# A change to a kernel

A Trainium2 kernel in Tile. Each change is traced through the code before it is run; then its result is given, and at the end why.

## The inputs

From the reference program:

~~~python
kernel_name = 'mk_gnn_resnorm_d1_gnn_r8_8e77fd'
~~~

The reference program's inputs, by name, type and shape:

~~~text
x: float32 [12500, 128]
src: int32 [412500]
dst: int32 [412500]
edge_attr_64: float32 [412500, 64]
L0_gnn_Wn: float32 [128, 128]
L0_gnn_bn: float32 [128]
L0_gnn_Wq: float32 [128, 128]
L0_gnn_bq: float32 [128]
L0_gnn_Wk: float32 [128, 128]
L0_gnn_bk: float32 [128]
L0_gnn_Wv: float32 [128, 128]
L0_gnn_bv: float32 [128]
L0_gnn_We: float32 [64, 128]
L0_gnn_be: float32 [128]
L0_gnn_A1: float32 [384, 128]
L0_gnn_b1: float32 [128]
L0_gnn_A2: float32 [128, 8]
L0_gnn_b2: float32 [8]
L0_gnn_gamma: float32 [128]
L0_gnn_beta: float32 [128]
~~~

## The kernel

This version passes the check below. Parts that the changes do not touch are left out, as marked.

~~~python
from contextlib import ExitStack
import numpy as np
import concourse.bass as bass
import concourse.tile as tile
from concourse import bass_isa, mybir
from concourse._compat import with_exitstack
from concourse.masks import make_identity
FP = mybir.dt.float32
BF = mybir.dt.bfloat16
I32 = mybir.dt.int32
AF = mybir.ActivationFunctionType
ALU = mybir.AluOpType
AX = mybir.AxisListType
PSUM = bass.MemoryType.PSUM
DRAM = bass.MemoryType.DRAM
P = 128
D = 128
DE = 64
H = 8
EPS = 1e-5
SLOPE = 0.2
NB = 7
GT = 8
CG = 4
AHEAD = 5
BLKS = 5
XA = 3
SPAN = 42
NP = 3
CUTS = 0, 0.41, 0.732, 1
R = 4
WR = 260
class Plan:
    def __init__(self, n, e, nb, groups):
        self.n, self.e, self.nb, self.groups = n, e, nb, groups
        cut = [round(groups * c) for c in CUTS]
        self.parts = list(zip(cut[:-1], cut[1:]))
        self.tiles, self.lo, self.fill = [], [], []
        for g0, g1 in self.parts:
            tiles, lo, fill = [], [], []
            for b in range(nb):
                mean = (min(e, g1 * GT * P) - g0 * GT * P) * max(0, -(-(n - b) // nb)) / n
                t = -(-int(np.ceil(mean + 4.4 * mean**0.5)) // P)
                f = min(t, -(-int(t * P - mean + 4.5 * mean**0.5) // P))
                tiles.append(t)
                fill.append(f)
                lo.append((t - f) * P)
            self.tiles.append(tiles)
            self.fill.append(fill)
            self.lo.append(lo)
        self.cap = [max(t) * P for t in self.tiles]
        self.trash = GT * P
        self.rows = [nb * c + self.trash for c in self.cap]
    def bounds(self):
        out = []
        for p in range(NP):
            first = np.arange(self.nb + 1) * self.cap[p]
            lo = first + np.array(self.lo[p] + [0])
            end = first + np.array([t * P for t in self.tiles[p]] + [self.trash])
            out.append(np.stack([first, lo, end]))
        return np.array(out, np.float32)
def general(
    ctx, tc, n_edges, x, xT, src, dst, ea, WqT, WkT, WeT, Wv, Wn, A1, A2, bq, bk, be, bv, bn, b1,
    b2, gamma, beta, out,
):
    nc = tc.nc
    nb = x.shape[1]
    rows = P * nb
    T = src.shape[1]
    G = T // GT
    HALF = GT * P // 2
    const = ctx.enter_context(tc.tile_pool(name="gconst", bufs=1))
    dram = ctx.enter_context(tc.tile_pool(name="gdram", bufs=1, space=DRAM))
    tq = dram.tile([rows, D], FP, name="tq")
    tk = dram.tile([rows, D], FP, name="tk")
    tv = dram.tile([rows, D], FP, name="tv")
    acc = [dram.tile([rows + P, D], FP, name=f"acc{r}") for r in range(R)]
    srcI = const.tile([P, T], I32)
    nc.sync.dma_start(out=srcI, in_=src)
    nc.vector.tensor_scalar(srcI, srcI, rows - 1, None, op0=ALU.min)
    dstI = const.tile([P, T], I32)
    nc.sync.dma_start(out=dstI, in_=dst)
    ident = const.tile([P, P], FP)
    make_identity(nc, ident)
    below = const.tile([P, P], FP)
# ... lines 86 to 90 left out
    spare = const.tile([P, 1], FP)
    nc.gpsimd.iota(spare, pattern=[[0, 1]], base=rows, channel_multiplier=1,
                   allow_small_or_imprecise_dtypes=True)
    eps = const.tile([P, 1], FP)
    nc.vector.memset(eps, EPS)
    def row_bcast(ap, n, name):
        t = const.tile([P, n], FP, name=name)
        nc.scalar.dma_start(out=t, in_=ap.to_broadcast([P, n]))
        return t
# ... lines 100 to 102 left out
    A2s = const.tile([D, H], FP)
    nc.scalar.dma_start(out=A2s, in_=A2)
    We2 = const.tile([P, 2, D], FP)
    with tc.tile_pool(name="gprep", bufs=1) as prep, tc.tile_pool(
        name="gnodes", bufs=3
    ) as nodes, tc.tile_pool(name="gpprep", bufs=1, space=PSUM) as pprep, tc.tile_pool(
        name="gpnode", bufs=4, space=PSUM
    ) as pnode:
        zero = prep.tile([P, (nb + 1) * D], FP)
# ... lines 112 to 124 left out
        for g in range(nb // NB):
            xt = nodes.tile([D, NB, P], FP)
            nc.sync.dma_start(out=xt, in_=xT[:, g * NB : (g + 1) * NB, :])
            ns = nodes.tile([P, 4, NB, D], FP)
            for j in range(NB):
                pn = pnode.tile([P, 4 * D], FP)
# ... lines 131 to 141 left out
    srcF = const.tile([P, T], FP)
    nc.vector.tensor_copy(srcF, srcI)
    toSpare = const.tile([P, T], FP)
    nc.vector.tensor_scalar(toSpare, srcF, -1.0, spare, op0=ALU.mult, op1=ALU.add)
    def gather(to, table, idx, t):
        nc.gpsimd.indirect_dma_start(
            out=to, out_offset=None, in_=table[:, :],
            in_offset=bass.IndirectOffsetOnAxis(ap=idx[:, t : t + 1], axis=0),
        )
    S = const.tile([P, T], FP)
    with tc.tile_pool(name="gea", bufs=3) as eap, tc.tile_pool(
        name="ggath", bufs=3
    ) as gp, tc.tile_pool(name="ghid", bufs=4) as hp, tc.tile_pool(
        name="gph", bufs=5, space=PSUM
    ) as php, tc.tile_pool(name="gpsc", bufs=2, space=PSUM) as pscp:
        for c0 in range(0, G, CG):
            ng = min(CG, G - c0)
            nt = ng * GT
            eat = eap.tile([P, CG, HALF], FP)
            nc.sync.dma_start(out=eat[:, :ng, :], in_=ea[:, c0 : c0 + ng, :])
            psc = pscp.tile([P, CG * GT, H], FP)
            for gi in range(ng):
                t0 = (c0 + gi) * GT
                qg = gp.tile([P, GT, D], FP)
                kg = gp.tile([P, GT, D], FP)
# ... lines 167 to 169 left out
                for h in range(2):
                    ph = php.tile([D, HALF], FP)
# ... lines 172 to 178 left out
                    low = hp.tile([D, HALF], FP)
                    nc.scalar.activation(low, ph, AF.Copy, scale=SLOPE)
                    hm = hp.tile([D, HALF], FP)
# ... lines 182 to 187 left out
            z = hp.tile([P, CG * GT, H], FP)
# ... lines 189 to 192 left out
            zl = hp.tile([P, CG * GT, H], FP)
# ... lines 194 to 199 left out
    t0 = n_edges // P
# ... lines 201 to 205 left out
    mx = const.tile([P, 1], FP)
    nc.vector.tensor_reduce(mx, S, AX.X, ALU.max)
    mxa = const.tile([P, 1], FP)
    nc.gpsimd.partition_all_reduce(mxa, mx, P, bass_isa.ReduceOp.max)
    nmx = const.tile([P, 1], FP)
    nc.vector.tensor_scalar(nmx, mxa, -1.0 / H, None, op0=ALU.mult)
    sm = const.tile([P, 1], FP)
    nc.scalar.activation(S, S, AF.Exp, bias=nmx, scale=1.0 / H, accum_out=sm)
    sma = const.tile([P, 1], FP)
    nc.gpsimd.partition_all_reduce(sma, sm, P, bass_isa.ReduceOp.add)
    rs = const.tile([P, 1], FP)
    nc.vector.reciprocal(rs, sma)
    nc.vector.tensor_scalar(S, S, rs, None, op0=ALU.mult)
    with tc.tile_pool(name="gvg", bufs=3) as vp, tc.tile_pool(
        name="gsel", bufs=2 * GT + 2
    ) as sp, tc.tile_pool(name="gscr", bufs=2) as scrp, tc.tile_pool(
        name="gidx", bufs=3
    ) as ip, tc.tile_pool(name="gso", bufs=3) as op_, tc.tile_pool(
        name="gpT", bufs=4, space=PSUM
    ) as pTp, tc.tile_pool(name="gpo", bufs=4, space=PSUM) as pop:
        def front(g):
            vg = vp.tile([P, GT, D], FP)
            for i in range(GT):
                gather(vg[:, i, :], tv, dstI, g * GT + i)
            cnt = ip.tile([P, GT], FP)
            sels = []
            for q in range(GT // 4):
                pT = pTp.tile([P, 4, P], FP)
# ... lines 234 to 238 left out
                for i in range(4):
                    j = q * 4 + i
                    t = g * GT + j
                    sel = sp.tile([P, P], FP)
# ... lines 243 to 246 left out
                    scr = scrp.tile([P, P], FP)
# ... lines 248 to 253 left out
            mv = ip.tile([P, GT], FP)
# ... lines 255 to 257 left out
            idx = ip.tile([P, GT], I32)
            nc.vector.tensor_tensor(idx, mv, srcF[:, cols], op=ALU.add)
            return vg, sels, idx
        def back(g, vg, sels, idx):
            so = op_.tile([P, GT, D], FP)
            for q in range(GT // 4):
                po = pop.tile([P, 4, D], FP)
# ... lines 265 to 282 left out
    with tc.tile_pool(name="gfin", bufs=2) as fp, tc.tile_pool(name="gst", bufs=4) as stp:
        for g in range(nb // NB):
            bl = slice(g * NB, (g + 1) * NB)
            xs = fp.tile([P, NB, D], FP)
            nc.scalar.dma_start(out=xs, in_=x[:, bl, :])
            parts = fp.tile([P, R, NB, D], FP)
# ... lines 289 to 293 left out
            y = fp.tile([P, NB, D], FP)
            nc.vector.tensor_add(y, parts[:, 0, :, :], parts[:, 1, :, :])
            y2 = fp.tile([P, NB, D], FP)
# ... lines 297 to 299 left out
def first_layer(nc, prep, pprep, WqT, WkT, WeT, Wv, Wn, A1, bq, bk, be, bv, bn, b1):
    A1s = prep.tile([D, 3, D], FP)
    nc.sync.dma_start(out=A1s, in_=A1.rearrange("(s k) d -> k s d", k=D))
    wT = prep.tile([D, 2, D], FP)
    nc.sync.dma_start(out=wT[:, 0, :], in_=WqT)
    nc.sync.dma_start(out=wT[:, 1, :], in_=WkT)
    weT2 = prep.tile([D, 2, DE], FP)
    for h in range(2):
        nc.sync.dma_start(out=weT2[:, h, :], in_=WeT)
    cols = prep.tile([D, 3], FP)
    for i, b in enumerate((bq, bk, be)):
        nc.sync.dma_start(out=cols[:, i : i + 1], in_=b)
    W = prep.tile([D, 4, D], FP)
    nc.sync.dma_start(out=W[:, 2, :], in_=Wv)
    nc.sync.dma_start(out=W[:, 3, :], in_=Wn)
    bias = prep.tile([P, 4, D], FP)
# ... lines 316 to 318 left out
    b1_b = prep.tile([P, D], FP)
    nc.sync.dma_start(out=b1_b, in_=b1.to_broadcast([P, D]))
    pw = pprep.tile([P, 2, D], FP)
# ... lines 322 to 324 left out
    pe = pprep.tile([P, D], FP)
# ... lines 326 to 328 left out
    WeS = prep.tile([P, D], FP)
    nc.vector.tensor_copy(WeS, pe)
    pb = pprep.tile([P, D], FP)
# ... lines 332 to 338 left out
def two_norms(nc, fp, stp, y, xs, gamma_b, beta_b, eps, out):
    def stats(y):
        mv = stp.tile([P, NB, 2], FP)
        for j in range(NB):
            st = stp.tile([P, 6], FP)
            nc.vector.bn_stats(st, y[:, j, :])
            nc.vector.bn_aggr(mv[:, j, :], st)
        sd = stp.tile([P, NB], FP)
        nc.scalar.activation(sd, mv[:, :, 1], AF.Sqrt, bias=eps)
        rstd = stp.tile([P, NB], FP)
        nc.vector.reciprocal(rstd, sd)
        return mv, rstd
    def normed(to, y, mv, rstd):
        for j in range(NB):
            nc.vector.tensor_scalar(
                to[:, j, :], y[:, j, :], mv[:, j, 0:1], rstd[:, j : j + 1],
                op0=ALU.subtract, op1=ALU.mult,
            )
    def wide(b):
        return b.rearrange("p (o d) -> p o d", o=1).to_broadcast([P, NB, D])
    n1 = fp.tile([P, NB, D], FP)
# ... lines 360 to 363 left out
    o = fp.tile([P, NB, D], FP)
# ... lines 365 to 369 left out
):
    nc = tc.nc
    nb = plan.nb
    T = src.shape[1]
    G = T // GT
    NBK = nb + 1
    EG = GT * P
    const = ctx.enter_context(tc.tile_pool(name="const", bufs=1))
    dram = ctx.enter_context(tc.tile_pool(name="dram", bufs=1, space=DRAM))
    qtab = dram.tile([P, nb, 3 * D], BF, name="qtab")
    kvtab = dram.tile([nb * P, 6 * D], BF, name="kvtab")
    htab = dram.tile([P, nb, D], FP, name="htab")
    atab = [dram.tile([P, nb, D], FP, name=f"atab{p}") for p in range(NP)]
    rtab = [dram.tile([plan.rows[p], WR], FP, name=f"rtab{p}") for p in range(NP)]
    mark = dram.tile([NP, 1], FP, name="mark")
    dtab = dram.tile([G, EG], BF, name="dtab")
    stab = dram.tile([G, 1], I32, name="stab")
    ident = const.tile([P, P], FP)
    make_identity(nc, ident)
    identB = const.tile([P, P], BF)
    nc.vector.tensor_copy(identB, ident)
    onesF = const.tile([P, P], FP)
    nc.vector.memset(onesF, 1.0)
    iotaB = const.tile([P, P], BF)
    nc.gpsimd.iota(iotaB, pattern=[[1, P]], base=0, channel_multiplier=0,
                   allow_small_or_imprecise_dtypes=True)
    iotaP = const.tile([P, 1], FP)
    nc.gpsimd.iota(iotaP, pattern=[[0, 1]], base=0, channel_multiplier=1,
                   allow_small_or_imprecise_dtypes=True)
    eps = const.tile([P, 1], FP)
    nc.vector.memset(eps, EPS)
    def row_bcast(ap, n, name):
        t = const.tile([P, n], FP, name=name)
        nc.scalar.dma_start(out=t, in_=ap.to_broadcast([P, n]))
        return t
    gamma_b = row_bcast(gamma, D, "gamma_b")
    beta_b = row_bcast(beta, D, "beta_b")
    A2s = const.tile([D, 32], FP)
    nc.vector.memset(A2s, 0.0)
    nc.scalar.dma_start(out=A2s[:, :H], in_=A2)
    b2_c = const.tile([P, 1], FP)
    nc.vector.memset(b2_c, 0.0)
    headsum = const.tile([P, 4], FP)
# ... lines 413 to 417 left out
    empty = const.tile([P, fmax, WR], FP)
    nc.gpsimd.memset(empty, 0.0)
    nc.vector.memset(empty[:, :, 2 * D : 2 * D + 1], -1e30)
    def fill(p, n, engine):
        tiles, cap = plan.tiles[p], plan.cap[p]
        b = 0
        while b < nb:
            m = 1
            while m < n and b + m < nb and (tiles[b + m], plan.fill[p][b + m]) == (
                tiles[b], plan.fill[p][b]
            ):
                m += 1
            rows, f = tiles[b] * P, plan.fill[p][b]
            if f:
                yield lambda b=b, m=m, rows=rows, f=f: engine.dma_start(
                    out=rtab[p][b * cap : (b + m) * cap, :]
                    .rearrange("(b c) w -> b c w", b=m)[:, rows - f * P : rows, :]
                    .rearrange("b (p k) w -> p b (k w)", p=P),
                    in_=empty[:, :f, :]
                    .rearrange("p (o k) w -> p o (k w)", o=1)
                    .to_broadcast([P, m, f * WR]),
                )
            b += m
    WeS = const.tile([P, D], FP)
    with tc.tile_pool(name="prep", bufs=1) as prep, tc.tile_pool(
        name="nodes", bufs=2
    ) as nodes, tc.tile_pool(name="xt", bufs=XA + 1) as xp, tc.tile_pool(name="pprep", bufs=1, space=PSUM) as pprep, tc.tile_pool(
        name="pnode", bufs=4, space=PSUM
    ) as pnode:
        W, We_, bias = first_layer(
# ... lines 448 to 453 left out
        def load_x(g):
            if g < ng:
                xts[g] = xp.tile([D, NB, P], FP, name="xt")
                nc.sync.dma_start(out=xts[g], in_=xT[:, g * NB : (g + 1) * NB, :])
        for g in range(XA):
            load_x(g)
        for g in range(ng):
            bl = slice(g * NB, (g + 1) * NB)
            xt = xts.pop(g)
            ns = nodes.tile([P, NB, 4, D], FP)
            for j in range(NB):
                pn = pnode.tile([P, 4, D], FP)
# ... lines 466 to 469 left out
            sq = nodes.tile([P, NB, 3, D], BF)
            skv = nodes.tile([P, NB, 3, 2, D], BF)
            rest = ns[:, :, 0:3, :]
            for s in range(3):
                nc.scalar.activation(sq[:, :, s, :], rest[:, :, 0, :], AF.Copy)
                nc.scalar.activation(skv[:, :, s, :, :], rest[:, :, 1:3, :], AF.Copy)
                if s < 2:
                    less = nodes.tile([P, NB, 3, D], FP)
# ... lines 478 to 487 left out
            nc.sync.dma_start(
                out=qtab[:, bl, :], in_=sq.rearrange("p b s d -> p b (s d)")
            )
            nc.sync.dma_start(
                out=kvtab.rearrange("(p b) w -> p b w", p=P)[:, bl, :],
                in_=skv.rearrange("p b s t d -> p b (s t d)"),
            )
            for piece in fills[len(fills) * g // ng : len(fills) * (g + 1) // ng]:
                piece()
    bad = const.tile([P, 2 + 2 * NP], FP)
    blk = const.tile([P, T], BF)
    srcl = const.tile([P, T], BF)
    twin = const.tile([P, T], BF)
    start = const.tile([1, G], I32)
    nc.gpsimd.memset(twin, 0.0)
    with tc.tile_pool(name="tmp", bufs=2) as tmp:
        CH = 104
        chunks = [(g, min(g + CH, G)) for g in range(0, G, CH)]
        mm = const.tile([P, 2, len(chunks)], FP)
        nc.vector.memset(mm, 0.0)
        for c, (g0, g1) in enumerate(chunks):
            m = g1 - g0
            dI = tmp.tile([CH, EG], I32)
            nc.sync.dma_start(out=dI[:m, :], in_=dst_g[g0:g1, :])
            first = tmp.tile([CH, 1], FP)
            nc.vector.tensor_scalar(
                first[:m, :], dI[:m, 0:1], float(nb * P - SPAN - 1), 0.0,
                op0=ALU.min, op1=ALU.max,
            )
            dl = tmp.tile([CH, EG], BF)
            nc.vector.tensor_scalar(dl[:m, :], dI[:m, :], first[:m, :], None, op0=ALU.subtract)
            nc.sync.dma_start(out=dtab[g0:g1, :], in_=dl[:m, :])
            row = tmp.tile([CH, 1], I32)
            nc.vector.tensor_scalar(row[:m, :], first[:m, :], 3.0, None, op0=ALU.mult)
            nc.sync.dma_start(out=stab[g0:g1, :], in_=row[:m, :])
            nc.vector.tensor_reduce(mm[:m, 0, c : c + 1], dl[:m, :], AX.X, ALU.max)
            nc.vector.tensor_reduce(mm[:m, 1, c : c + 1], dl[:m, :], AX.X, ALU.min)
            ts = slice(g0 * GT, g1 * GT)
            sI = tmp.tile([P, CH * GT], I32)
            nc.sync.dma_start(out=sI[:, : m * GT], in_=src[:, ts])
            q = tmp.tile([P, CH * GT], FP)
            qm, sm = q[:, : m * GT], sI[:, : m * GT]
            nc.vector.tensor_scalar(
                qm, sm, 1.0 / nb, 0.5 / nb - 0.5, op0=ALU.mult, op1=ALU.add
            )
            nc.vector.tensor_scalar(qm, qm, 1.5 * 2.0**23, None, op0=ALU.add)
            nc.vector.tensor_scalar(qm, qm, 1.5 * 2.0**23, None, op0=ALU.subtract)
            nc.scalar.activation(srcl[:, ts], qm, AF.Copy)
            pad = tmp.tile([P, CH * GT], FP)
            nc.vector.tensor_scalar(
                pad[:, : m * GT], sm, nb * P - 0.5, float(nb), op0=ALU.is_gt, op1=ALU.mult
            )
            nc.vector.scalar_tensor_tensor(qm, qm, -float(nb), sm, op0=ALU.mult, op1=ALU.add)
            nc.vector.tensor_add(blk[:, ts], qm, pad[:, : m * GT])
            bg = blk[:, ts].rearrange("p (g t) -> p g t", t=GT)
            tg = twin[:, ts].rearrange("p (g t) -> p g t", t=GT)
            for d in range(1, GT):
                same = tmp.tile([P, CH, GT], BF)
                nc.vector.tensor_tensor(
                    same[:, :m, d:], bg[:, :, d:], bg[:, :, : GT - d], op=ALU.is_equal
                )
                nc.vector.tensor_add(tg[:, :, d:], tg[:, :, d:], same[:, :m, d:])
        lim = const.tile([P, 2], FP)
        for i, (op, most) in enumerate(((ALU.max, SPAN - 1.0), (ALU.min, 0.0))):
            nc.vector.tensor_reduce(lim[:, i : i + 1], mm[:, i, :], AX.X, op)
            sign = 1.0 if op == ALU.max else -1.0
            nc.vector.tensor_scalar(
                bad[:, i : i + 1], lim[:, i : i + 1], sign, -sign * most, op0=ALU.mult, op1=ALU.add
            )
        nc.sync.dma_start(out=start, in_=stab.rearrange("g o -> o g"))
    node = const.tile([P, 1], FP)
    nc.vector.tensor_scalar(node, iotaP, 1.0 / 3, -1.0 / 3, op0=ALU.mult, op1=ALU.add)
    nc.vector.tensor_scalar(node, node, 1.5 * 2.0**23, None, op0=ALU.add)
    nc.vector.tensor_scalar(node, node, 1.5 * 2.0**23, None, op0=ALU.subtract)
    spare = const.tile([P, 1], FP)
    nc.vector.tensor_scalar(
# ... lines 564 to 566 left out
    above = const.tile([P, P], BF)
    nc.gpsimd.memset(above, 1.0)
    nc.gpsimd.affine_select(
        out=above, in_=above, compare_op=ALU.is_gt, fill=0.0, base=0,
        pattern=[[1, P]], channel_multiplier=-1,
    )
    rest = const.tile([P, P], BF)
    nc.vector.tensor_scalar(rest, above, -1.0, 1.0, op0=ALU.mult, op1=ALU.add)
    work = ctx.enter_context(ExitStack())
    pool = lambda name, bufs, **k: work.enter_context(tc.tile_pool(name=name, bufs=bufs, **k))
    one = pool("one", 1)
    eap = pool("ea", 3)
    wp = pool("win", 2)
    kvp = pool("kvs", 3)
    lp = pool("plc", 2)
    ixp = pool("idx", 6)
    rp = pool("rec", 8)
    pkvp = pool("pkv", 1, space=PSUM)
    pcp = pool("pcn", 1, space=PSUM)
    bp = pool("blk", BLKS)
    qp = pool("qs", BLKS)
    slp = pool("sl", 7)
    rowp = pool("row", 2)
    hp = pool("hid", 2)
    op_ = pool("oht", 2)
    zp_ = pool("z", 1)
    scp = pool("sc", 3)
    selp = pool("sel", 2)
    srow = pool("srow", 3, space=DRAM)
    php = pool("ph", 2, space=PSUM)
    pscp = pool("psc", 1, space=PSUM)
    psmp = pool("psm", 1, space=PSUM)
    paccp = pool("pacc", 1, space=PSUM)
    def make(p):
        g0, g1 = plan.parts[p]
        nxt = one.tile([P, NBK], FP, name="run")
        nc.sync.dma_start(out=nxt[0:1, :], in_=bounds[p, 0:1, :])
        pc = pcp.tile([P, NBK], FP, name="pc")
        nc.tensor.matmul(
            pc, onesF[0:1, :], nxt[0:1, :], start=True, stop=False, skip_group_check=True
        )
        data, ohds, ohs, few, ats, idxs = {}, {}, {}, {}, {}, {}
        def load(g):
            if g >= g1:
                return
            eat = eap.tile([P, EG // 2], FP)
            nc.sync.dma_start(out=eat, in_=ea[:, g, :])
            dstb = eap.tile([P, EG], BF)
            nc.sync.dma_start(out=dstb, in_=dtab[g : g + 1, :].to_broadcast([P, EG]))
            row = nc.values_load(
                start[0:1, g : g + 1], engines=[mybir.EngineType.SP],
                skip_runtime_bounds_check_because="starts are held within the table on the chip",
            )
            kvs = kvp.tile([P, 2 * D], BF)
            nc.sync.dma_start(
                out=kvs,
                in_=kvtab.rearrange("n (s w) -> (n s) w", s=3)[bass.ds(row, P), :],
            )
            data[g] = eat, dstb, kvs
        def onehots(g):
            if g >= g1:
                return
            oh = lp.tile([P, GT, NBK], BF)
            nc.vector.tensor_tensor(
                oh,
                blk[:, g * GT : (g + 1) * GT]
                .rearrange("p (t o) -> p t o", o=1).to_broadcast([P, GT, NBK]),
                iotaB[:, :NBK].rearrange("p (o b) -> p o b", o=1).to_broadcast([P, GT, NBK]),
                op=ALU.is_equal,
            )
            four = one.tile([P, GT // 2, NBK], BF, name="four")
            nc.vector.tensor_add(four, oh[:, : GT // 2, :], oh[:, GT // 2 :, :])
            few[g] = lp.tile([P, GT // 4, NBK], BF, name="few")
            nc.vector.tensor_add(few[g], four[:, : GT // 4, :], four[:, GT // 4 :, :])
            ohd = wp.tile([P, EG], BF)
            nc.vector.tensor_scalar(ohd, data[g][1], node, None, op0=ALU.is_equal)
            ohds[g], ohs[g] = ohd, oh
        def count(g, m):
            for i in range(GT // 4):
                nc.tensor.matmul(
                    pc, m, few[g][:, i, :], start=False, stop=False, skip_group_check=True
                )
        def before(g):
            if g >= g1:
                return
            count(g, above)
            ats[g] = one.tile([P, GT, NBK], FP, name="ats")
            nc.vector.tensor_tensor(
                ats[g],
                pc.rearrange("p (o b) -> p o b", o=1).to_broadcast([P, GT, NBK]), ohs.pop(g),
                op=ALU.mult,
            )
        def places(g):
            if g >= g1:
                return
            pos = lp.tile([P, GT], FP)
            nc.vector.tensor_reduce(pos, ats.pop(g), AX.X, ALU.add)
            idx = ixp.tile([P, GT], I32)
            nc.vector.scalar_tensor_tensor(
                idx, pos, float(plan.rows[p] - GT), twin[:, g * GT : (g + 1) * GT],
                op0=ALU.min, op1=ALU.add,
            )
            idxs[g] = idx
        def after(g):
            if g < g1:
                count(g, rest)
                few.pop(g)
        def rows(g, j):
            (eat, _, kvs), ohd = data[g], ohds[g]
            pk = pkvp.tile([P, 2, 2, 2 * D], FP, name="pkv")
            for h in range(2):
                for i in range(2):
                    t = h * (GT // 2) + j + i
                    nc.tensor.matmul(
                        pk[:, h, i, :], ohd[:, t * P : (t + 1) * P], kvs,
                        start=(i == 0), stop=False,
                    )
            for i in range(2):
                for h in range(2):
                    nc.tensor.matmul(
                        pk[:, h, i, :D],
                        eat[h * DE : (h + 1) * DE, (j + i) * P : (j + i + 1) * P],
                        WeS[h * DE : (h + 1) * DE, :], start=False, stop=(i == 1),
                    )
            return pk
        def evacuate(g, j, pk):
            rec = rp.tile([P, 2, 2, WR], FP)
            nc.scalar.activation(rec[:, :, :, : 2 * D], pk, AF.Copy)
            nc.scalar.activation(
                rec[:, :, :, 2 * D :],
                srcl[:, g * GT : (g + 1) * GT]
                .rearrange("p (h t o) -> p h t o", h=2, o=1)[:, :, j : j + 2, :]
                .to_broadcast([P, 2, 2, WR - 2 * D]),
                AF.Copy,
            )
            for h in range(2):
                for i in range(2):
                    t = h * (GT // 2) + j + i
                    nc.gpsimd.nop()
                    one_tile = nc.gpsimd.indirect_dma_start(
                        out=rtab[p][:, :],
                        out_offset=bass.IndirectOffsetOnAxis(ap=idxs[g][:, t : t + 1], axis=0),
                        in_=rec[:, h, i, :], in_offset=None,
                    ).ins
                    tc.declare_no_dep(one_tile, group=f"rows{p}", reason="rows of their own")
                    tc.add_to_no_dep_group(f"rows{p}", one_tile)
            return rec
        load(g0)
        load(g0 + 1)
        onehots(g0)
        before(g0)
        places(g0)
        after(g0)
        pk = None
        for g in range(g0, g1):
            if pk is not None:
                evacuate(g - 1, 2, pk)
                idxs.pop(g - 1)
            yield
            load(g + 2)
            pk = rows(g, 0)
            onehots(g + 1)
            yield
# ... lines 730 to 739 left out
            yield
        rec = evacuate(g1 - 1, 2, pk)
        nc.vector.memset(rec[:, :, :, 0:1], 0.0)
        nc.sync.dma_start(out=mark[p : p + 1, :], in_=rec[0:1, 0, 0, 0:1])
        runf = one.tile([P, NBK], FP, name="run")
        nc.vector.tensor_copy(runf, pc)
        for i in range(2):
            lim = one.tile([P, NBK], FP, name="lim")
            nc.sync.dma_start(
                out=lim, in_=bounds[p, i + 1 : i + 2, :].to_broadcast([P, NBK])
            )
            nc.vector.tensor_tensor(
                lim, lim if i == 0 else runf, runf if i == 0 else lim, op=ALU.subtract
            )
            nc.vector.tensor_reduce(bad[:, 2 + 2 * p + i : 3 + 2 * p + i], lim, AX.X, ALU.max)
    units = [(p, b) for p in range(NP) for b in range(nb) if plan.tiles[p][b]]
    NU = NP * nb
    ref = const.tile([P, NU + 1], FP)
    nc.vector.memset(ref, 3e38)
    sums = const.tile([P, NU], FP)
    nc.vector.memset(sums, 0.0)
    TM = max(max(t) for t in plan.tiles)
    last = [NU]
    state = {}
    def sums_of(p):
        bs = [b for b in range(nb) if plan.tiles[p][b]]
        plans, s0, first, ends = [], 2 * AHEAD, 0, []
        for b in bs:
            nt = plan.tiles[p][b]
            groups = []
            nk = 0
            for t0 in range(0, nt, 16):
                m = min(16, nt - t0)
                groups.append((t0, m, nk))
                nk += -(-m // 4)
            load_at = len(ends) if len(ends) < BLKS else ends[-BLKS] + 1
            s0 = max(s0, load_at + 10, first - 6 - 2 * (-(-min(16, nt) // 4) - 1))
            first = max(s0 + 2 * nk + 7, first + 2 * nk if ends else 0)
            ends.append(first + 2 * nk + 3)
            plans.append((b, nt, groups, nk, s0, load_at, first))
            s0 += 2 * nk
        steps = {}
        def do(step, fn, *args):
            steps.setdefault(max(step, 0), []).append((fn, args))
        def load(i):
            b, nt = plans[i][:2]
            cap = plan.cap[p]
            rt = bp.tile([P, TM, WR], FP)
            nc.sync.dma_start(
                out=rt[:, :nt, :],
                in_=rtab[p][b * cap : b * cap + nt * P, :].rearrange("(p t) w -> p t w", p=P),
            )
            qs = qp.tile([P, 3, D], BF)
            nc.sync.dma_start(out=qs.rearrange("p s d -> p (s d)"), in_=qtab[:, b, :])
            state[i] = dict(rt=rt, qs=qs, hm={}, oh={}, sel={})
        def turn(i):
            st, nt = state[i], plans[i][1]
            st["sl"] = slp.tile([P, TM], BF, name="sl")
            nc.vector.tensor_copy(st["sl"][:, :nt], st["rt"][:, :nt, 2 * D])
            st["pT"] = pscp.tile([P, 4 * P], FP, name="psc")
            nc.tensor.matmul(
                st["pT"][:nt, :P], st["sl"][:, :nt], identB, start=True, stop=True
            )
        def turned(i):
            st, nt = state[i], plans[i][1]
            st["slT"] = scp.tile([TM, P], BF, name="slT")
            nc.vector.tensor_copy(st["slT"][:nt, :], st.pop("pT")[:nt, :P])
        def put(i):
            st, nt = state[i], plans[i][1]
            st["row"] = srow.tile([TM, P], BF, name="row")
            nc.sync.dma_start(out=st["row"][:nt, :], in_=st.pop("slT")[:nt, :])
        def spread(i):
            st, nt = state[i], plans[i][1]
            st["rowB"] = rowp.tile([P, TM * P], BF, name="rowB")
            nc.sync.dma_start(
                out=st["rowB"][:, : nt * P],
                in_=st.pop("row")[:nt, :].rearrange("t e -> (t e)")[None, :]
                .to_broadcast([P, nt * P]),
            )
        def onehot(i, t0, n, k):
            st = state[i]
            st["oh"][k] = op_.tile([P, 4 * P], BF, name="ohT")
            nc.vector.tensor_scalar(
                st["oh"][k][:, : n * P], st["rowB"][:, t0 * P : (t0 + n) * P], iotaP, None,
                op0=ALU.is_equal,
            )
        def hidden(i, t0, c, n, k):
            st = state[i]
            oh = st["oh"].pop(k)
            ph = php.tile([D, 4 * P], FP, name="ph")
            for j in range(n):
                nc.tensor.matmul(
                    ph[:, j * P : (j + 1) * P], st["rt"][:, t0 + j, :D], ident,
                    is_transpose=True, start=(j == 0), stop=False,
                )
            for s in range(3):
                nc.tensor.matmul(
                    ph[:, : n * P], st["qs"][:, s, :], oh[:, : n * P], start=False, stop=(s == 2)
                )
            if c == 0:
                st["hm"][t0] = hp.tile([D, min(16, TM) * P], FP, name="hm")
            st["ph", k] = ph
        def sloped(i, t0, c, n, k):
            hm = state[i]["hm"][t0 - c][:, c * P : (c + n) * P]
            nc.scalar.activation(hm, state[i]["ph", k][:, : n * P], AF.Copy, scale=SLOPE)
        def leaky(i, t0, c, n, k):
            hm, ph = state[i]["hm"][t0 - c][:, c * P : (c + n) * P], state[i].pop(("ph", k))
            nc.vector.tensor_tensor(hm, ph[:, : n * P], hm, op=ALU.max)
        def slices(m):
            sw = -(-m // 4)
            return sw, [(j, min(sw, m - j)) for j in range(0, m, sw)]
        def scores(i, t0, m):
            st = state[i]
            sw, sl = slices(m)
            hm = st["hm"].pop(t0)
            psc = pscp.tile([P, 4 * P], FP, name="psc")
# ... lines 856 to 864 left out
        def biased(i):
            st = state[i]
            psc, pieces = st["z"]
            z = zp_.tile([P, 4 * P], FP, name="z")
            st["z"] = z, pieces
            for p0, p1, n in pieces:
                nc.scalar.activation(
                    z[p0:p1, : n * P], psc[p0:p1, : n * P], AF.Identity, bias=b2_c[p0:p1, :]
                )
        def leaky_scores(i):
            z, pieces = state[i]["z"]
            for p0, p1, n in pieces:
                zs = z[p0:p1, : n * P]
                nc.vector.scalar_tensor_tensor(zs, zs, SLOPE, zs, op0=ALU.mult, op1=ALU.max)
        def heads(i, t0, m):
            st = state[i]
            sw, sl = slices(m)
            if t0 == 0:
                st["psS"] = psmp.tile([P, 4 * P], FP, name="psm")
# ... lines 884 to 891 left out
        def maxima(i):
            st, nt = state[i], plans[i][1]
            st["S"] = scp.tile([P, TM], FP, name="S")
            nc.vector.scalar_tensor_tensor(
                st["S"][:, :nt], st["sl"][:, :nt], 0.0, st["psS"][:, :nt],
                op0=ALU.min, op1=ALU.add,
            )
            st["mx"] = scp.tile([P, 1], FP, name="mx")
            nc.vector.tensor_reduce(st["mx"], st["S"][:, :nt], AX.X, ALU.max)
        def maximum(i):
            st = state[i]
            psS = st["psS"]
            nc.tensor.matmul(
                psS[:, P : 2 * P], st.pop("mx").to_broadcast([P, P]), ident, start=True, stop=True
            )
        def reference(i):
            st, u = state[i], p * nb + plans[i][0]
            psS = st.pop("psS")
            m1 = scp.tile([P, 1], FP, name="m1")
            nc.vector.tensor_reduce(m1, psS[:, P : 2 * P], AX.X, ALU.max)
            nc.vector.scalar_tensor_tensor(
                ref[:, u : u + 1], m1, -1.0 / H, ref[:, last[0] : last[0] + 1],
                op0=ALU.mult, op1=ALU.min,
            )
            last[0] = u
        def weights(i):
            st, nt, u = state[i], plans[i][1], p * nb + plans[i][0]
            st["w"] = scp.tile([P, TM], FP, name="w")
            nc.scalar.activation(
                st["w"][:, :nt], st.pop("S")[:, :nt], AF.Exp, bias=ref[:, u : u + 1],
                scale=1.0 / H, accum_out=sums[:, u : u + 1],
            )
        def select(i, t0, n):
            st = state[i]
            ohs = selp.tile([P, 4, P], BF, name="ohs")
            nc.vector.tensor_tensor(
                ohs[:, :n, :],
                iotaB.rearrange("p (o e) -> p o e", o=1).to_broadcast([P, n, P]),
                st["sl"][:, t0 : t0 + n].rearrange("p (t o) -> p t o", o=1)
                .to_broadcast([P, n, P]),
                op=ALU.is_equal,
            )
            st["sel"][t0] = ohs
        def weigh(i, t0, n):
            st = state[i]
            ohs = st["sel"].pop(t0)
            ohw = selp.tile([P, 4, P], FP, name="ohw")
            for j in range(n):
                nc.scalar.activation(
                    ohw[:, j, :], ohs[:, j, :], AF.Copy, scale=st["w"][:, t0 + j : t0 + j + 1]
                )
            st["sel"][t0] = ohw
        def add(i, t0, n):
            st, nt = state[i], plans[i][1]
            if t0 == 0:
                st["pa"] = paccp.tile([P, D], FP, name="pa")
            ohw = st["sel"].pop(t0)
            for j in range(n):
                nc.tensor.matmul(
                    st["pa"], ohw[:, j, :], st["rt"][:, t0 + j, D : 2 * D],
                    start=(t0 + j == 0), stop=(t0 + j == nt - 1),
                )
        def total(i):
            st = state[i]
            st["part"] = scp.tile([P, D], FP, name="part")
            nc.vector.tensor_copy(st["part"], st.pop("pa"))
        def store(i):
            nc.sync.dma_start(out=atab[p][:, plans[i][0], :], in_=state.pop(i)["part"])
        for i, (b, nt, groups, nk, s0, load_at, f) in enumerate(plans):
            do(load_at, load, i)
            do(s0 - 7, turn, i)
            do(s0 - 6, turned, i)
            do(s0 - 6, put, i)
            do(s0 - 4, spread, i)
            for t0, m, k0 in groups:
                for c in range(0, m, 4):
                    n, k = min(4, m - c), k0 + c // 4
                    s = s0 + 2 * k
                    do(s - 2, onehot, i, t0 + c, n, k)
                    do(s, hidden, i, t0 + c, c, n, k)
                    do(s + 1, sloped, i, t0 + c, c, n, k)
                    do(s + 2, leaky, i, t0 + c, c, n, k)
                do(s + 4, scores, i, t0, m)
                do(s + 5, biased, i)
                do(s + 6, leaky_scores, i)
                do(s + 8, heads, i, t0, m)
            do(f, maxima, i)
            do(f + 1, maximum, i)
            do(f + 2, reference, i)
            do(f + 3, weights, i)
            for j, t0 in enumerate(range(0, nt, 4)):
                n = min(4, nt - t0)
                do(f + 1 + 2 * j, select, i, t0, n)
                do(f + 3 + 2 * j, weigh, i, t0, n)
                do(f + 5 + 2 * j, add, i, t0, n)
            do(f + 5 + 2 * j + 1, total, i)
            do(f + 5 + 2 * j + 2, store, i)
        return [steps.get(s, []) for s in range(max(steps) + 1)]
    with tc.manual_schedule():
        for p in range(NP + 1):
            a = make(p) if p < NP else iter(())
            b = sums_of(p - 1) if p else []
            na = 6 * (plan.parts[p][1] - plan.parts[p][0]) if p < NP else 0
            done = 0
            fills = [f for k in range(1, NP) for f in fill(k, 1, nc.sync)] if p == 0 else []
            filled, n0 = 0, na * 9 // 10
            for i, _ in enumerate(a):
                while filled < len(fills) and filled * n0 < i * len(fills):
                    fills[filled]()
                    filled += 1
                while done < len(b) and done * na < i * len(b):
                    for fn, args in b[done]:
                        fn(*args)
                    done += 1
            for step in b[done:]:
                for fn, args in step:
                    fn(*args)
    if len(units) < NU:
        skipped = [(p, b) for p in range(NP) for b in range(nb) if (p, b) not in units]
        none = const.tile([P, D], FP)
        nc.vector.memset(none, 0.0)
        for p, b in skipped:
            nc.sync.dma_start(out=atab[p][:, b, :], in_=none)
    pm = psmp.tile([P, 4 * P], FP, name="psm")
    nm = ref[:, last[0] : last[0] + 1]
    fac = const.tile([P, NU], FP)
    nc.scalar.activation(fac, ref[:, :NU], AF.Exp, bias=nm, scale=-1.0)
    zz = const.tile([P, NU], FP)
    nc.vector.tensor_mul(zz, sums, fac)
    zp = const.tile([P, 1], FP)
    nc.vector.tensor_reduce(zp, zz, AX.X, ALU.add)
    nc.tensor.matmul(pm[:, 1:2], onesF, zp, start=True, stop=True)
    rs = const.tile([P, 1], FP)
    nc.vector.reciprocal(rs, pm[:, 1:2])
    nc.vector.tensor_scalar(fac, fac, rs, None, op0=ALU.mult)
    bd = const.tile([P, 1], FP)
    nc.vector.tensor_reduce(bd, bad, AX.X, ALU.max)
    nc.tensor.matmul(pm[0:1, P : 2 * P], bd, ident, start=True, stop=True)
    b1x = const.tile([1, 1], FP)
    nc.vector.tensor_reduce(b1x, pm[0:1, P : 2 * P], AX.X, ALU.max)
    nc.vector.tensor_scalar(flag, b1x, 0.0, None, op0=ALU.is_gt)
    work.close()
    fp = pool("fin", 2)
    stp = pool("st", 4)
    for g in range(nb // NB):
        bl = slice(g * NB, (g + 1) * NB)
        xs = fp.tile([P, NB, D], FP)
        nc.sync.dma_start(out=xs, in_=x[:, bl, :])
        hs = fp.tile([P, NB, D], FP)
        nc.sync.dma_start(out=hs, in_=htab[:, bl, :])
        parts = fp.tile([P, NP, NB, D], FP)
# ... lines 1043 to 1053 left out
def kernel_body(tc, n, n_edges, x, xT, src, dst, dst_g, bounds, *rest):
    nc = tc.nc
    plan = Plan(n, n_edges, x.shape[1], src.shape[1] // GT)
    with tc.tile_pool(name="flag", bufs=1) as fpool:
        flag = fpool.tile([1, 1], I32)
        with ExitStack() as ctx:
            sorted_path(ctx, tc, plan, flag, x, xT, src, dst, dst_g, bounds, *rest)
        other = nc.values_load(flag[0:1, 0:1], min_val=0, max_val=1)
        with tc.If(other > 0):
            with ExitStack() as ctx:
                general(ctx, tc, n_edges, x, xT, src, dst, *rest)
def kernel(**inputs):
# ... lines 1066 to 1070 left out
    nb = -(-n // (P * NB)) * NB
    groups = -(-e // (P * GT))
    ep = groups * GT * P
    plan = Plan(n, e, nb, groups)
    def padded(v, rows, fill=0):
        o = np.full((rows, *v.shape[1:]), fill, v.dtype)
        o[: v.shape[0]] = v
        return o
# ... lines 1079 to 1102 left out
    for name, v in ins.items():
        v = np.ascontiguousarray(v)
        arrays[f"in_{name}"] = v
        args.append(
            nc.dram_tensor(
# ... lines 1108 to 1110 left out
    out = nc.dram_tensor("out_0", (P, nb, d), FP, kind="ExternalOutput").ap()
# ... lines 1112 to 1116 left out
~~~

## The check

Each version is built for the chip and then run in the instruction-level simulator with its race detector on. The run must end, and the outputs must be finite and agree with the reference within bounds. A version can fail by a data race, a semaphore race, a deadlock, NaN or inf, wrong values, a read of memory that it has not written, or a refusal by the build. The simulator fills memory that was never written with NaN and refuses most reads of bytes that still belong to an earlier tile. Tile gives a tile its slot at its first write; tiles of one tag take their slots in the order in which the code first writes them, while other ready work may be reordered; a deadlock over slots is found when the kernel is built.

## Change 1, to the kernel above

~~~diff
--- before.py
+++ after.py
@@ -8,6 +8,7 @@
 FP = mybir.dt.float32
 BF = mybir.dt.bfloat16
 I32 = mybir.dt.int32
+U8 = mybir.dt.uint8
 AF = mybir.ActivationFunctionType
 ALU = mybir.AluOpType
 AX = mybir.AxisListType
@@ -27,7 +28,7 @@
 XA = 3
 SPAN = 42
 NP = 3
-CUTS = 0, 0.41, 0.732, 1
+CUTS = 0, 0.379, 0.732, 1
 R = 4
 WR = 260
 class Plan:
@@ -495,11 +496,10 @@
             for piece in fills[len(fills) * g // ng : len(fills) * (g + 1) // ng]:
                 piece()
     bad = const.tile([P, 2 + 2 * NP], FP)
-    blk = const.tile([P, T], BF)
-    srcl = const.tile([P, T], BF)
-    twin = const.tile([P, T], BF)
+    blk = const.tile([P, T], U8)
+    srcl = const.tile([P, T], U8)
+    twin = const.tile([P, T], U8)
     start = const.tile([1, G], I32)
-    nc.gpsimd.memset(twin, 0.0)
     with tc.tile_pool(name="tmp", bufs=2) as tmp:
         CH = 104
         chunks = [(g, min(g + CH, G)) for g in range(0, G, CH)]
@@ -538,15 +538,20 @@
                 pad[:, : m * GT], sm, nb * P - 0.5, float(nb), op0=ALU.is_gt, op1=ALU.mult
             )
             nc.vector.scalar_tensor_tensor(qm, qm, -float(nb), sm, op0=ALU.mult, op1=ALU.add)
-            nc.vector.tensor_add(blk[:, ts], qm, pad[:, : m * GT])
-            bg = blk[:, ts].rearrange("p (g t) -> p g t", t=GT)
-            tg = twin[:, ts].rearrange("p (g t) -> p g t", t=GT)
+            bf = tmp.tile([P, CH * GT], BF)
+            nc.vector.tensor_add(bf[:, : m * GT], qm, pad[:, : m * GT])
+            nc.scalar.activation(blk[:, ts], bf[:, : m * GT], AF.Copy)
+            bg = bf[:, : m * GT].rearrange("p (g t) -> p g t", t=GT)
+            tw = tmp.tile([P, CH * GT], BF)
+            nc.gpsimd.memset(tw, 0.0)
+            tg = tw[:, : m * GT].rearrange("p (g t) -> p g t", t=GT)
             for d in range(1, GT):
                 same = tmp.tile([P, CH, GT], BF)
                 nc.vector.tensor_tensor(
                     same[:, :m, d:], bg[:, :, d:], bg[:, :, : GT - d], op=ALU.is_equal
                 )
                 nc.vector.tensor_add(tg[:, :, d:], tg[:, :, d:], same[:, :m, d:])
+            nc.scalar.activation(twin[:, ts], tw[:, : m * GT], AF.Copy)
         lim = const.tile([P, 2], FP)
         for i, (op, most) in enumerate(((ALU.max, SPAN - 1.0), (ALU.min, 0.0))):
             nc.vector.tensor_reduce(lim[:, i : i + 1], mm[:, i, :], AX.X, op)
@@ -577,14 +582,13 @@
     one = pool("one", 1)
     eap = pool("ea", 3)
     wp = pool("win", 2)
-    kvp = pool("kvs", 3)
+    kvp = pool("kvs", 5)
     lp = pool("plc", 2)
     ixp = pool("idx", 6)
     rp = pool("rec", 8)
     pkvp = pool("pkv", 1, space=PSUM)
     pcp = pool("pcn", 1, space=PSUM)
-    bp = pool("blk", BLKS)
-    qp = pool("qs", BLKS)
+    qp = pool("qs", 5)
     slp = pool("sl", 7)
     rowp = pool("row", 2)
     hp = pool("hid", 2)
@@ -605,14 +609,23 @@
         nc.tensor.matmul(
             pc, onesF[0:1, :], nxt[0:1, :], start=True, stop=False, skip_group_check=True
         )
+        pair = [None]
         data, ohds, ohs, few, ats, idxs = {}, {}, {}, {}, {}, {}
         def load(g):
             if g >= g1:
                 return
-            eat = eap.tile([P, EG // 2], FP)
-            nc.sync.dma_start(out=eat, in_=ea[:, g, :])
-            dstb = eap.tile([P, EG], BF)
-            nc.sync.dma_start(out=dstb, in_=dtab[g : g + 1, :].to_broadcast([P, EG]))
+            if (g - g0) % 2 == 0:
+                m = min(2, g1 - g)
+                eat = eap.tile([P, 2, EG // 2], FP)
+                nc.sync.dma_start(out=eat[:, :m, :], in_=ea[:, g : g + m, :])
+                dstb = eap.tile([P, 2, EG], BF)
+                nc.sync.dma_start(
+                    out=dstb[:, :m, :].rearrange("p g e -> p (g e)"),
+                    in_=dtab[g : g + m, :].rearrange("g e -> (g e)")[None, :]
+                    .to_broadcast([P, m * EG]),
+                )
+                pair[0] = eat, dstb
+            eat, dstb = (t[:, (g - g0) % 2, :] for t in pair[0])
             row = nc.values_load(
                 start[0:1, g : g + 1], engines=[mybir.EngineType.SP],
                 skip_runtime_bounds_check_because="starts are held within the table on the chip",
@@ -711,8 +724,8 @@
                     tc.declare_no_dep(one_tile, group=f"rows{p}", reason="rows of their own")
                     tc.add_to_no_dep_group(f"rows{p}", one_tile)
             return rec
-        load(g0)
-        load(g0 + 1)
+        for g in range(4):
+            load(g0 + g)
         onehots(g0)
         before(g0)
         places(g0)
@@ -723,7 +736,7 @@
                 evacuate(g - 1, 2, pk)
                 idxs.pop(g - 1)
             yield
-            load(g + 2)
+            load(g + 4)
             pk = rows(g, 0)
             onehots(g + 1)
             yield
@@ -761,7 +774,7 @@
     TM = max(max(t) for t in plan.tiles)
     last = [NU]
     state = {}
-    def sums_of(p):
+    def sums_of(p, bp, blks):
         bs = [b for b in range(nb) if plan.tiles[p][b]]
         plans, s0, first, ends = [], 2 * AHEAD, 0, []
         for b in bs:
@@ -772,30 +785,37 @@
                 m = min(16, nt - t0)
                 groups.append((t0, m, nk))
                 nk += -(-m // 4)
-            load_at = len(ends) if len(ends) < BLKS else ends[-BLKS] + 1
-            s0 = max(s0, load_at + 10, first - 6 - 2 * (-(-min(16, nt) // 4) - 1))
-            first = max(s0 + 2 * nk + 7, first + 2 * nk if ends else 0)
+            load_at = len(ends) if len(ends) < blks else ends[-blks] + 1
+            s0 = max(s0, load_at + 12, first - 3 - 2 * (-(-min(16, nt) // 4) - 1))
+            first = max(s0 + 2 * nk + 5, first + 2 * nk if ends else 0)
             ends.append(first + 2 * nk + 3)
             plans.append((b, nt, groups, nk, s0, load_at, first))
             s0 += 2 * nk
-        steps = {}
+        steps, pair = {}, [None]
         def do(step, fn, *args):
             steps.setdefault(max(step, 0), []).append((fn, args))
         def load(i):
             b, nt = plans[i][:2]
             cap = plan.cap[p]
-            rt = bp.tile([P, TM, WR], FP)
+            rt = bp.tile([P, nt, WR], FP)
             nc.sync.dma_start(
-                out=rt[:, :nt, :],
+                out=rt,
                 in_=rtab[p][b * cap : b * cap + nt * P, :].rearrange("(p t) w -> p t w", p=P),
             )
-            qs = qp.tile([P, 3, D], BF)
-            nc.sync.dma_start(out=qs.rearrange("p s d -> p (s d)"), in_=qtab[:, b, :])
-            state[i] = dict(rt=rt, qs=qs, hm={}, oh={}, sel={})
-        def turn(i):
+            if i % 2 == 0:
+                qs = qp.tile([P, 2, 3, D], BF)
+                m = min(2, nb - b)
+                nc.sync.dma_start(
+                    out=qs[:, :m, :, :].rearrange("p b s d -> p b (s d)"), in_=qtab[:, b : b + m, :]
+                )
+                pair[0] = qs
+            state[i] = dict(rt=rt, qs=pair[0][:, i % 2, :, :], hm={}, oh={}, sel={})
+        def sources(i):
             st, nt = state[i], plans[i][1]
             st["sl"] = slp.tile([P, TM], BF, name="sl")
             nc.vector.tensor_copy(st["sl"][:, :nt], st["rt"][:, :nt, 2 * D])
+        def turn(i):
+            st, nt = state[i], plans[i][1]
             st["pT"] = pscp.tile([P, 4 * P], FP, name="psc")
             nc.tensor.matmul(
                 st["pT"][:nt, :P], st["sl"][:, :nt], identB, start=True, stop=True
@@ -959,6 +979,7 @@
             nc.sync.dma_start(out=atab[p][:, plans[i][0], :], in_=state.pop(i)["part"])
         for i, (b, nt, groups, nk, s0, load_at, f) in enumerate(plans):
             do(load_at, load, i)
+            do(s0 - 8, sources, i)
             do(s0 - 7, turn, i)
             do(s0 - 6, turned, i)
             do(s0 - 6, put, i)
@@ -969,15 +990,15 @@
                     s = s0 + 2 * k
                     do(s - 2, onehot, i, t0 + c, n, k)
                     do(s, hidden, i, t0 + c, c, n, k)
-                    do(s + 1, sloped, i, t0 + c, c, n, k)
-                    do(s + 2, leaky, i, t0 + c, c, n, k)
-                do(s + 4, scores, i, t0, m)
-                do(s + 5, biased, i)
-                do(s + 6, leaky_scores, i)
-                do(s + 8, heads, i, t0, m)
+                    do(s, sloped, i, t0 + c, c, n, k)
+                    do(s + 1, leaky, i, t0 + c, c, n, k)
+                do(s + 3, scores, i, t0, m)
+                do(s + 3, biased, i)
+                do(s + 4, leaky_scores, i)
+                do(s + 6, heads, i, t0, m)
             do(f, maxima, i)
-            do(f + 1, maximum, i)
-            do(f + 2, reference, i)
+            do(f + 2, maximum, i)
+            do(f + 3, reference, i)
             do(f + 3, weights, i)
             for j, t0 in enumerate(range(0, nt, 4)):
                 n = min(4, nt - t0)
@@ -987,10 +1008,16 @@
             do(f + 5 + 2 * j + 1, total, i)
             do(f + 5 + 2 * j + 2, store, i)
         return [steps.get(s, []) for s in range(max(steps) + 1)]
+    blk_pool = ctx.enter_context(ExitStack())
     with tc.manual_schedule():
         for p in range(NP + 1):
             a = make(p) if p < NP else iter(())
-            b = sums_of(p - 1) if p else []
+            b = []
+            if p:
+                most = max(plan.tiles[p - 1])
+                blks = BLKS * TM // most
+                b = sums_of(p - 1, blk_pool.enter_context(
+                    tc.tile_pool(name=f"blk{p - 1}", bufs=blks)), blks)
             na = 6 * (plan.parts[p][1] - plan.parts[p][0]) if p < NP else 0
             done = 0
             fills = [f for k in range(1, NP) for f in fill(k, 1, nc.sync)] if p == 0 else []
@@ -1006,6 +1033,7 @@
             for step in b[done:]:
                 for fn, args in step:
                     fn(*args)
+            blk_pool.close()
     if len(units) < NU:
         skipped = [(p, b) for p in range(NP) for b in range(nb) if (p, b) not in units]
         none = const.tile([P, D], FP)
~~~

### Trace

**Step 1. Inventory in diff order.**
- `U8` is new. `CUTS` moves from 0.41 to 0.379, which alters parts, tiles, caps and `TM`.
- `blk`, `srcl` and `twin` become `U8`, and the whole-tile memset of `twin` is gone.
- Each chunk gets `bf` and `tw` in `tmp`, with ACT copies into `blk` and `twin`.
- `kvs` goes from 3 to 5. The common `blk` pool is removed. `qs` has 5 slots of two blocks.
- `load(g)` in `make` fetches `eat` and `dstb` in pairs and runs four groups ahead.
- `sums_of` takes `bp, blks`. `rt` is `[P, nt, WR]`, `qs` is paired, `sources` is split from `turn`.
- Steps move: `sloped`, `leaky`, `scores`, `biased`, `leaky_scores`, `heads`, `maximum`, `reference`, plus the formulas for `s0` and `first`.
- A `blk{p-1}` pool opens and closes per part.

**Step 2. CUTS.** `Plan` derives `parts`, `tiles`, `cap`, `rows` and `bounds()` from `CUTS`, and each table and limit reads that plan. No other printed constant encodes 0.41. The middle part grows to 0.353 and the last stays 0.268, so part 0 at 0.379 still gives `TM`.

**Step 3. Do the values fit uint8?** `srcl` holds the rounded quotient, 0..127, or about 128 for padding. `blk` holds the remainder 0..nb-1 plus `nb` for padding. `iotaB[:, :NBK]` forces nb+1 ≤ 128, so padding near `nb` fits. The +0.5/nb - 0.5 bias makes the rounding a floor, so no remainder is negative. `twin` counts at most 7. All are integers and exact in BF and U8.

**Step 4. Who writes them now?** `tw` is fully memset per chunk before `tg` accumulates. `bf[:, : m * GT]` is written by the add and read as `bg` over the same columns. The copies cover `ts`, and the chunks cover 0..G, so `blk` and `twin` are complete although the memset went. Readers are a DVE `is_equal` (U8 with BF), a DVE `scalar_tensor_tensor` with `twin` as in1, and an ACT Copy of `srcl`. All operands are in SBUF. The Trainium skill says the Vector engine computes in fp32 with conversion, and that 1-byte types may start anywhere. The narrow-write hazard concerns PSUM only.

**Step 5. Paired loads: eap with 3 slots.** Before the loop, g0..g0+3 fill two pairs. Trip g0: `load(g0+4)` takes the third slot, with pairs (0,1), (2,3), (4,5) live. Trip g0+1: `load(g0+5)` reuses `pair[0]`, index 1. Trip g0+2: `load(g0+6)` needs the slot of (0,1). The last uses of that pair are the `rows` calls of group 1, within the previous trip. Its `onehots` came earlier still. The evacuation at the trip's start touches `pk` and not that pair, so no cycle arises. An odd tail gives `m = 1`, and index 1 is never asked for because `g >= g1` returns. The pairing parity is relative to `g0`, so an odd `g0` is harmless.

**Step 6. Shapes of those DMAs.** `eat[:, :m, :]` receives `ea[:, g:g+m, :]`, [P, m, 512]. `dstb` receives m·1024 contiguous `dtab` elements broadcast, the same order as `(g e)`. The slices are 2-D, so the `rows` and `onehots` indexing holds. `kvs` has g..g+4 live, five slots, and the sixth comes after `rows(g-1, ...)`. The register `row` is used at once.

**Step 7. qs pairs.** Block i even loads b and b+1, and `m = min(2, nb - b)` stops at the table end. Block i odd reads index 1 of the same pair, and `load_at` rises with i, so the loads come in order. With `blks = BLKS * TM // most`, the last part gives about 6 or 7. `load(10)` takes the sixth pair and needs block 1 past `hidden`. Since `load_at = ends[-blks] + 1`, block 3 has already ended. Five slots suffice.

**Step 8. psS, one slot.** The last `heads` is at s0+2nk-2+6 = s0+2nk+4, and `first` ≥ s0+2nk+5, so `maxima` follows. The next block's `heads` is at s0'+2(nk'-1)+6 ≥ first+3. `reference` of the previous block is at first+3 and is listed first, since i is smaller. Closed by `first - 3 - 2 * (...)`.

**Step 9. z, ph, hm, psc.** `biased` to `heads` spans 3 steps, as before. `scores` to `heads` shortens from 4 to 3. `hidden` is listed before `sloped` in the same step, and `leaky` at s+1 precedes `scores` at s+3. For nk = 4, `scores` and `biased` sit at s0+9 and `turn(i+2)` at s0+16-7 = s0+9, later in the list, so psc is free. Could a load-bound block flip parity, so that `scores(i)` is issued between `turn(i')` and `turned(i')`? Then the PE write waits for a DVE copy that depends only on `turn`. DVE work ahead of it does not need `scores(i)`. No cycle is visible between the queues.

**Step 10. Weights.** Within step f+3 the list order is `reference`, `weights`, `weigh(0)`, `select(1)`, so `ref[:, u]`, `w` and `ohs` exist when used. `maximum` at f+2 follows `maxima` at f. `pa`: the last add is at f+2nk+3, `total` at f+2nk+4, and the next add at ≥ f+2nk+5.

**Step 11. sources and slp.** `s0 >= load_at + 12` puts `sources` at least four steps after the load. The first block has s0 = 12, so `sources` is at 4. `sl` lives from s0-8 to about s0+4nk+4. That is 28 steps against a spacing of 8 at nk = 4, and 20 against 4 at nk = 2. Both are within 7 slots.

**Step 12. Per-part pool.** `blks * most <= BLKS * TM`, so no pool exceeds the old size. The call sits after the `work` pools and closes before `work.close()`, so the nesting is a stack. At p = 0 the close is empty, and an `ExitStack` can be refilled. All tiles of `b` have their last readers issued before the close: `b[done:]` is drained first. Reuse by the next `rt` is a tracked release.

**Step 13. Space.** Growth is `eat` +6 KiB, `dstb` +6 KiB, `kvs` +1 KiB, `qs` +3.75 KiB, near 17 KiB. Savings are 3T bytes, about 5 KiB of `rt` per tile that `TM` falls, and some `rowB` and `hm`. No total is formed here. `tmp` grows about 6.5 KiB, but closes before `work` opens.

**Step 14. Weighing.** No certain fault was met. The riskiest new access is the fourth `eat`/`dstb` pair, closed by the order of `load(g + 4)` after all of group g-1's `rows`. For psS it is the `first - 3` term. What remains is the unsummed space and slot order in the manual schedule. The forecast is a pass.

Verdict before the run: it passes the check (chance of passing: 77 in 100).

### Result

The version passed the check.

## Why change 1 passed

A near version deadlocked:

~~~text
DeadlockException: Deadlock detected!
Tile qs_59006 (needed by I-59007, InstDMACopy from kernel.py::808) is waiting for a slot of tag 'qs' (without tag= or offset=, a tile's tag is its name) of pool 'qs' (bufs=3); all of that tag's slots are held by qs_58980, qs_58986, qs_58994.
Tile xs_69517 (needed by I-69518, InstDMACopy from kernel.py::1067) is waiting for a slot of tag 'xs' (without tag= or offset=, a tile's tag is its name) of pool 'fin' (bufs=2); all of that tag's slots are held by xs_69315, xs_69416.
[cut]
~~~

From that version to this one:

~~~diff
--- before.py
+++ after.py
@@ -589,5 +589,5 @@
     pkvp = pool("pkv", 1, space=PSUM)
     pcp = pool("pcn", 1, space=PSUM)
-    qp = pool("qs", 3)
+    qp = pool("qs", 5)
     slp = pool("sl", 7)
     rowp = pool("row", 2)
~~~

The place where this could most easily have broken is the start of `sums_of`. While `len(ends) < blks`, `load_at = len(ends)`, so block i is loaded at step i. The first `s0` is 12, so no `hidden` has yet read `qs`. Each even block takes a slot for two blocks. The last part spans 0.268 against 0.379 for the largest, so `blks = BLKS * TM // most` likely gives 7. Blocks 0, 2, 4 and 6 then claim four pairs before step 12. `qp = pool("qs", 5)` holds them.

With `qp = pool("qs", 3)` the fourth claim waits, as the message shows: three holders and `qs_59006` waiting. The four tile numbers span only 26, which fits back-to-back early loads; which part it was is likely the last. Under `tc.manual_schedule()` the waiting DMA stands on the sync queue ahead of the `spread` DMA of block 0 (step 8), which through `onehot` feeds `hidden`, the reader that would free the slot; the `put` of block 0 is listed before `load(6)` in step 6. The `xs` line is likely downstream: `fin` comes after the stalled work. In steady state `load_at = ends[-blks] + 1` leaves the old pairs read. The slot rule comes from the message, the counts from the code.

On a chip. No chip run of this version is shown, and a pass in the simulator leaves that open.

The trace in hindsight. The forecast was right. Step 7 decided it: "Five slots suffice" is true, and its "about 6 or 7" agrees with the recount. It tested only `load(10)`, the first reuse of a slot, and not the startup, where 7 blocks need four pairs before the first `hidden`; that is where the near version likely broke. Step 5 leaned on `rows` calls partly among left-out lines, and step 9 on left-out parts of `scores`. The pass settles step 9's doubt about queue order and step 13's unsummed space. The last step named the `eat`/`dstb` pair as riskiest and did not name `qs`.

To carry over. When one tile begins to serve two blocks and the prefetch depth grows at the same time, count the slots claimed during the startup loads, before the first reader is issued, as well as at the first reuse.
